# A change to a kernel

A Trainium2 kernel in raw Bass. Each change is traced through the code before it is run; then its result is given, and at the end why.

## The inputs

From the reference program:

~~~python
kernel_name = 'mk_prb_d2_jaxref_r8_184e05'
~~~

The reference program's inputs, by name, type and shape:

~~~text
L0_attn_h_t: float32 [8, 1024, 128]
L0_attn_W_DQ: float32 [128, 32]
L0_attn_b_DQ: float32 [32]
L0_attn_W_UQ: float32 [32, 1024]
L0_attn_b_UQ: float32 [1024]
L0_attn_W_DKV: float32 [128, 32]
L0_attn_b_DKV: float32 [32]
L0_attn_W_UK: float32 [32, 1024]
L0_attn_b_UK: float32 [1024]
L0_attn_W_UV: float32 [32, 1024]
L0_attn_b_UV: float32 [1024]
L0_attn_W_QR: float32 [32, 256]
L0_attn_b_QR: float32 [256]
L0_attn_W_KR: float32 [128, 32]
L0_attn_b_KR: float32 [32]
L0_attn_W_O: float32 [1024, 128]
L0_attn_b_O: float32 [128]
L0_ffn_router_w: float32 [8, 128]
L0_ffn_w_gate: float32 [8, 256, 128]
L0_ffn_w_up: float32 [8, 256, 128]
L0_ffn_w_down: float32 [8, 128, 256]
L1_attn_qkv_w: float32 [384, 128]
L1_attn_qkv_b: float32 [384]
L1_attn_proj_w: float32 [128, 128]
L1_attn_proj_b: float32 [128]
L1_ffn_router_weight: float32 [8, 128]
L1_ffn_router_bias: float32 [8]
L1_ffn_gate_up_proj: float32 [8, 512, 128]
L1_ffn_gate_up_proj_bias: float32 [8, 512]
L1_ffn_down_proj: float32 [8, 128, 256]
L1_ffn_down_proj_bias: float32 [8, 128]
~~~

## The kernel

This version passes the check below. Parts that the changes do not touch are left out, as marked.

~~~python
from contextlib import ExitStack
import numpy as np
import concourse.bass as bass
from concourse import mybir
F32 = mybir.dt.float32
F32R = mybir.dt.float32r
ALU = mybir.AluOpType
ACT = mybir.ActivationFunctionType
X = mybir.AxisListType.X
P = 128
BATCH = 8
SEQ = 1024
NT = SEQ // P
# ... lines 14 to 19 stand in the diff
SCALE = 1.0 / float(np.sqrt(DK + DR))
QUAD = P // DC
# ... lines 22 to 39 stand in the diff
NEXT_TRANSPOSE = 14
H1, D1 = 16, 8
EPS1 = 1e-6
E, F = 8, 256
# ... lines 44 to 59 left out
FLOW_OUT = 22
# ... lines 61 to 67 stand in the diff
CHUNKS = E * FH
CHUNK_SLOTS = 4
CHUNK = 2 * 2 * P
BLOCKS = (2 * SEQ + E * (P - 1)) // P
ROWS = BLOCKS * P
BLOCK_GROUPS = -(-BLOCKS // 4)
TRANSPOSE_LAG = 2
BLOCK_DOWN_LAG = 4
GATHERS = 4
# ... lines 77 to 87 stand in the diff
    t = use_of(w - lag)[1]
    return t // QUAD if t is not None and t % QUAD == QUAD - 1 else None
class Signal:
    def __init__(self, sem, per, start):
        self.sem, self.per, self.start = sem, per, start
    def at(self, b, k):
        return k if b is None else b.times(self.per) + (self.start + k)
class Sequence:
    def __init__(self, index):
        self.index = index
    def times(self, n):
        return self.index * n
def two_layer_kernel(nc, ins, out):
    with ExitStack() as ctx:
        def sb(name, shape, dt=F32):
            return ctx.enter_context(nc.sbuf_tensor(name, shape, dt))
        def signal(name, per=0, start=0):
            return Signal(ctx.enter_context(nc.semaphore(name)), per, start)
        x_in = sb("x_in", [P, NT, D])
        x_mid = sb("x_mid", [P, NT, D])
# ... lines 108 to 110 left out
        var_eps = sb("var_eps", [P, NT])
# ... lines 112 to 118 stand in the diff
        latent = sb("latent", [P, NT, DC])
# ... lines 120 to 127 stand in the diff
        w_parts = nc.dram_tensor("w_parts", (CHUNKS, P, CHUNK), F32, kind="Internal").ap()
        w_prep = q_parts[:, :, :, :].rearrange("p a b c -> p (a b c)").rearrange("p (s f h c) -> p s f h c", s=2, h=2, c=2 * P)
        room = probsT[:, :, :].rearrange("p a b -> p (a b)")
# ... lines 131 to 153 left out
        top1, top2, r_s1, r_s2 = (sb(f"top_{c}", [P, NT]) for c in "abcd")
# ... lines 155 to 157 left out
        gate_rows = nc.dram_tensor("gate_rows", (E, SEQ), F32, kind="Internal").ap()
        ffn = sb("ffn", [P, 12, BANK])
# ... lines 160 to 172 stand in the diff
        x_norm = [x_norm_first[:, :, :], probs[:, 2, :].rearrange("p (n d) -> p n d", d=D)]
        w_res = sb("w_res", [P, E, 2, 2 * F], F32R)
        w_res_flat = w_res[:, :, :, :].rearrange("p e h c -> p (e h c)")
        chosen = sb("chosen", [P, NT + 1, E])
        sorted_sb = sb("sorted_sb", [P, NT + 1, E])
# ... lines 178 to 182 left out
        before = sb("before", [P, P])
# ... lines 184 to 186 left out
        x_rows = nc.dram_tensor("x_rows", (ROWS, D), F32, kind="Internal").ap()
# ... lines 188 to 194 stand in the diff
        same_head = sb("same_head", [P, H1, D1])
# ... lines 196 to 199 left out
        b_k = sb("b_k", [P, 1])
        w_dkv = sb("w_dkv", [P, DC])
        b_dkv = sb("b_dkv", [P, DC])
        w_o = sb("w_o", [P, QUADS, D])
        b_o = sb("b_o", [P, D])
# ... lines 205 to 227 left out
        b_dq1 = prep(DC + 1, 1)
        q_rope = prep(DC + 1, H0, DR)
# ... lines 230 to 235 stand in the diff
        pool_consts = signal("pool_consts")
        prep_mm = signal("prep_mm")
        prep_sb = signal("prep_sb")
        prep_act = signal("prep_act")
        x_loaded = signal("x_loaded", 16, start=16)
        x_taken = signal("x_taken", 1)
        y_stored = signal("y_stored", 16, start=1)
        dve_step = signal("dve_step", DVE_STEPS, start=DVE_STEPS_BEFORE)
        var_ready = signal("var_ready", 2, start=1)
        rstd_ready = signal("rstd_ready", 2, start=1)
        norm_ready = signal("norm_ready", 2 * NT, start=NT)
# ... lines 247 to 254 stand in the diff
        q_high = signal("q_high", H0)
        q_ready = signal("q_ready", H0)
        scores_ready = signal("scores_ready", TILES)
        max_ready = signal("max_ready", TILES)
        exp_done = signal("exp_done", TILES)
        pT_low = signal("pT_low", TILES)
        pT_high = signal("pT_high", TILES)
        low_copied = signal("low_copied", TILES)
        high_copied = signal("high_copied", TILES)
        inv_ready = signal("inv_ready", GROUPS)
# ... lines 265 to 272 stand in the diff
        rows_zeroed = signal("rows_zeroed")
        chosen_ready = signal("chosen_ready", 1)
        prefix_mm = signal("prefix_mm", 1)
        prefix_taken = signal("prefix_taken", 1)
# ... lines 277 to 290 left out
        ys_ready = signal("ys_ready", BLOCK_GROUPS)
        ys_stored = signal("ys_stored", 16 * BLOCK_GROUPS)
        gathered = [signal(f"gathered{i}", 16 * 2 * NT // GATHERS) for i in range(GATHERS)]
# ... lines 294 to 311 left out
        h_ready = signal("h_ready", UNITS)
# ... lines 313 to 319 stand in the diff
        qk_ready = signal("qk_ready", 1)
# ... lines 321 to 347 left out
        rows = [(b_dkv, "b_DKV", DC), (b_o_in, "b_O", D), (b_qkv, "b_QKV", 3 * D), (b_proj, "b_PROJ", D),
                (b_router, "b_ROUTER", E)]
# ... lines 350 to 352 left out
        def _(sp):
# ... lines 354 to 363 left out
            sp.dma_start(x_rows[:, :].rearrange("(j p) d -> p j d", p=P), ys).then_inc(rows_zeroed.sem, 16)
            for i in range(2):
                sp.wait_ge(prep_low.sem, i + 1)
# ... lines 367 to 369 left out
            for i in range(2):
                sp.wait_ge(parts_stored[i].sem, 16)
# ... lines 372 to 375 left out
            for f in range(CHUNK_SLOTS):
                load_chunk(f)
            for index in range(BATCH):
                b = Sequence(index)
                sp.wait_ge(x_taken.sem, x_taken.at(b, 1))
                sp.dma_start(x_in[:, :, :], ins["x"][bass.ds((index + 1) % BATCH, 1), :, :].rearrange("a (n p) d -> p (a n) d", p=P)
                             ).then_inc(x_loaded.sem, 16)
                sp.wait_ge(scattered.sem, scattered.at(b, 16 * 2 * NT))
                sp.sem_inc(rows_complete.sem, 1)
                sp.dma_start(xs, x_rows[:, :].rearrange("(j p) d -> p j d", p=P)).then_inc(xs_loaded.sem, 16)
                for q in range(BLOCK_GROUPS):
                    part = group_blocks(q)
                    sp.wait_ge(ys_ready.sem, ys_ready.at(b, q + 1))
                    sp.dma_start(y_rows[part[0] * P:(part[-1] + 1) * P, :].rearrange("(j p) d -> p j d", p=P),
                                 ys[:, part[0]:part[-1] + 1, :]).then_inc(ys_stored.sem, 16)
                sp.wait_ge(gateT_ready.sem, gateT_ready.at(b, 1))
                sp.dma_start(gate_rows[:, :], gate_wT).then_inc(rows_stored.sem, 16)
                sp.wait_ge(rows_stored.sem, rows_stored.at(b, 16))
                def load_row(e):
                    if e >= GATE_SLOTS:
                        sp.wait_ge(h_ready.sem, h_ready.at(b, (e - GATE_SLOTS + 1) * UNITS_EACH))
# ... lines 397 to 400 left out
                for f in range(CHUNK_SLOTS, CHUNKS + CHUNK_SLOTS):
                    if f % FH == 0 and GATE_SLOTS <= f // FH < E:
# ... lines 403 to 409 stand in the diff
        @block.gpsimd
        def _(pool):
            nc.gpsimd.memset(minus_half[:, :], -0.5).then_inc(pool_consts.sem, 1)
            nc.gpsimd.memset(ident[:, :], 0.0).then_inc(pool_consts.sem, 1)
# ... lines 414 to 429 left out
            nc.gpsimd.memset(before[:, :], 1.0).then_inc(pool_consts.sem, 1)
# ... lines 431 to 433 left out
            nc.gpsimd.memset(probs[:, :, :], 0.0).then_inc(rows_zeroed.sem, 1)
            def inverse_deviation(b, k):
                pool.wait_ge(var_ready.sem, var_ready.at(b, k))
# ... lines 437 to 444 stand in the diff
                    for n in range(NT):
# ... lines 446 to 449 left out
                pool.wait_ge(ys_stored.sem, ys_stored.at(b, 16 * BLOCK_GROUPS))
# ... lines 451 to 483 left out
        def _(act):
# ... lines 485 to 491 left out
            def copy_xT(b, l, before, bank):
                for c in range(2):
                    act.wait_ge(normT_ready.sem, normT_ready.at(b, before + c + 1))
                    nc.scalar.copy(xT[l][:, c * BANK:(c + 1) * BANK], ps[:, bank + c, :]).then_inc(xT_ready.sem, 1)
# ... lines 496 to 499 left out
            def copy_gatesT(b):
                act.wait_ge(gateT_mm.sem, gateT_mm.at(b, 1))
                nc.scalar.copy(gate_wT, banks(4)[0:E, :]).then_inc(gateT_ready.sem, 1)
            def experts_out(b):
                for c in range(HALVES):
                    act.wait_ge(down_done.sem, down_done.at(b, UNITS))
# ... lines 506 to 515 stand in the diff
                act.wait_ge(parts_stored[i].sem, 16)
            act.wait_ge(rows_zeroed.sem, 17)
            for index in range(BATCH):
                b = Sequence(index)
                def query_high(h):
                    act.wait_ge(q_proj.sem, q_proj.at(b, h + 1))
                    nc.scalar.activation(q_parts[:, h % QUAD, 0, :], banks(2 * (h % 2)), ACT.Identity,
                                         bias=b_q[:, h:h + 1]).then_inc(q_high.sem, 1)
                def split_high():
                    act.wait_ge(xT_ready.sem, xT_ready.at(b, 2))
                    nc.scalar.copy(x_high, xT[1]).then_inc(x_high_ready.sem, 1)
                def attention_step(w):
                    t = use_of(w - T_LAG)[1]
                    if t is not None:
# ... lines 530 to 536 stand in the diff
                    if t is not None:
                        if t >= 3:
                            act.wait_ge(pT_high.sem, pT_high.at(b, t - 2))
                        g = t // QUAD
                        if g >= 2 and t % QUAD == 0:
                            act.wait_ge(inv_ready.sem, inv_ready.at(b, g - 1))
                        act.wait_ge(max_ready.sem, max_ready.at(b, t + 1))
                        nc.scalar.activation(probs[:, t % 3, :], banks(2 * (t % 2)), ACT.Exp,
                                             bias=neg_max[:, t % 4:t % 4 + 1],
                                             accum_out=row_sum[:, g % 2, t % QUAD:t % QUAD + 1]
# ... lines 547 to 559 stand in the diff
                    act.wait_ge(xsT_mm.sem, xsT_mm.at(b, q + 1))
                    nc.scalar.copy(xs_parts[0][:, 4 * P * q:4 * P * q + n], ps[:, 2, 0:n]).then_inc(xs_high_ready.sem, 1)
                tokens_high(0)
                for j in range(BLOCKS + BLOCK_DOWN_LAG):
# ... lines 564 to 571 left out
                    if 0 <= i < BLOCKS:
# ... lines 573 to 575 left out
# ... lines 576 to 582 stand in the diff
# ... lines 583 to 611 left out
        def _(dve):
# ... lines 613 to 642 left out
            def link(ins, aggregates_next=False):
                count[0] += 1
                ins.then_inc(dve_step.sem, 1)
                dve.wait_ge(dve_step.sem, dve_step.at(b, count[0]))
                if aggregates_next:
                    nc.vector.memset(spare[:, 0:1], 0.0)
            def norm_stats(x, tiles):
                for n in tiles:
                    last = nc.vector.bn_stats(stats[:, n, :], x[:, n, :])
                return last
            def norm_variance():
                for n in range(NT):
                    last = nc.vector.bn_aggr(mean_var[:, n, :], stats[:, n, :])
# ... lines 656 to 658 left out
            def norm_apply(l, x, tiles):
                for n in tiles:
# ... lines 661 to 669 stand in the diff
# ... lines 670 to 676 left out
            for index in range(BATCH):
# ... lines 678 to 693 left out
                def route_two():
# ... lines 695 to 719 left out
                    for k, (top, total) in enumerate(((top1, r_s1), (top2, r_s2))):
# ... lines 721 to 734 left out
# ... lines 735 to 741 stand in the diff
                    link(nc.vector.tensor_tensor(r_a[:, :, :], sorted_sb[:, NT, :].unsqueeze(2).to_broadcast([P, E, NT]),
                                                 steps_of_p[:, :].unsqueeze(1).to_broadcast([P, E, NT]), ALU.is_gt))
# ... lines 744 to 793 left out
                def experts_add():
                    for c in range(2):
                        dve.wait_ge(y_mm.sem, y_mm.at(b, c + 1))
                        nc.vector.tensor_tensor(
                            x_mid[:, 4 * c:4 * c + 4, :], x_mid[:, 4 * c:4 * c + 4, :],
                            ps[:, c, :].rearrange("p (n d) -> p n d", d=D), ALU.add).then_inc(y_added.sem, 1)
                route, place = route_two(), places()
                def split_low():
                    dve.wait_ge(x_high_ready.sem, x_high_ready.at(b, 1))
# ... lines 803 to 808 stand in the diff
                        nc.vector.scalar_tensor_tensor(
                            q_parts[:, h % QUAD, 1, :], banks(2 * (h % 2)), b_q[:, h:h + 1],
                            q_parts[:, h % QUAD, 0, :].bitcast(F32), ALU.add, ALU.subtract).then_inc(q_ready.sem, 1)
                    if t is not None:
                        if t >= 4:
                            dve.wait_ge(exp_done.sem, exp_done.at(b, t - 3))
# ... lines 815 to 817 left out
                    t = use_of(w - T_LAG)[1]
                    if t is not None:
# ... lines 820 to 855 stand in the diff
                        next(route)
                        nc.vector.tensor_tensor(latent[:, :, :],
# ... lines 858 to 871 stand in the diff
                    nc.vector.tensor_tensor(xs_parts[1][:, 4 * P * q:4 * P * q + n], ps[:, 2, 0:n],
                                            xs_parts[0][:, 4 * P * q:4 * P * q + n].bitcast(F32), ALU.subtract
                                            ).then_inc(xs_low_ready.sem, 1)
                def outputs(q):
                    part = group_blocks(q)
# ... lines 877 to 883 stand in the diff
# ... lines 884 to 886 left out
                        nc.vector.tensor_tensor(block_h[j % 3].rearrange("p (a c) -> p a c", a=FH),
                                                block_s[j % 3].rearrange("p (a c) -> p a c", a=FH),
                                                ps[:, j % 2, :].rearrange("p (a k c) -> p a k c", a=FH, k=2)[:, :, 1, :],
                                                ALU.mult).then_inc(block_done.sem, 1)
                    if j % 4 == 1 and j // 4 + 1 < BLOCK_GROUPS:
                        tokens_low(j // 4 + 1)
# ... lines 893 to 899 stand in the diff
                            dve.wait_ge(x_loaded.sem, x_loaded.at(b, 16))
                        last = norm_stats(x_in, (2 * k, 2 * k + 1))
# ... lines 902 to 905 left out
                    if NORM_APPLY <= j < NORM_APPLY + NT // 2:
                        k = j - NORM_APPLY
                        if k == 0:
# ... lines 909 to 932 stand in the diff
                def limits(u):
                    f = u // HALVES
# ... lines 935 to 937 left out
                    nc.vector.tensor_scalar(ffn_g[:, u % 3, :], ps[:, u % 2, :], b_gate[:, f:f + 1], LIMIT,
                                            ALU.add, ALU.min).then_inc(gate_lim.sem, 1)
                    if u >= 3:
                        dve.wait_ge(gu_done.sem, gu_done.at(b, u - 2))
                    nc.vector.tensor_scalar(ffn_u[u % 3], ps[:, 2 + u % 2, :], b_up[:, f:f + 1], 1.0 + LIMIT,
                                            ALU.add, ALU.min).then_inc(up_lim.sem, 1)
# ... lines 944 to 1042 left out
        def _(pe):
# ... lines 1044 to 1140 left out
            def chosen_experts(b, beside):
# ... lines 1142 to 1160 left out
                def turn(j):
# ... lines 1162 to 1164 left out
                    for i in range(FH):
                        mm = nc.tensor.transpose(ps[:, 3 + j % 2, i * P:(i + 1) * P], block_h[j % 3][:, i * P:(i + 1) * P],
                                                 ident[:, :])
                    mm.then_inc(hT_mm.sem, 1)
# ... lines 1169 to 1176 stand in the diff
                        mm = nc.tensor.matmul(ps[:, 5 + q % 2, (j % 4) * D:(j % 4 + 1) * D],
                                              block_hT[j % 3][:, i * P:(i + 1) * P],
                                              w_down_flat[:, bass.ds(first[j] + i * D, D)],
# ... lines 1180 to 1187 stand in the diff
# ... lines 1188 to 1200 left out
            for index in range(BATCH):
                b = Sequence(index)
                def scores(t):
                    j, n = t % QUAD, (t // QUAD) % NT
                    if t == 0:
# ... lines 1206 to 1253 stand in the diff
                                              xT[0][:, c * BANK:(c + 1) * BANK], start=True, stop=True)
                    mm.then_inc(q_proj.sem, 1)
                def attention_step(w):
                    before_h, before_t = use_of(w - 2)
                    if w == 0:
# ... lines 1259 to 1267 stand in the diff
                        queries(h)
                    if w == 0:
                        for n in range(NT):
                            mm = nc.tensor.matmul(ps[:, 5, n * DC:(n + 1) * DC], xT[0][:, n * P:(n + 1) * P],
                                                  w_dkv[:, :], start=True, stop=True)
                        mm.then_inc(latent_mm.sem, 1)
                        router(b, 0, 5, NT * DC)
                    if t is not None:
                        scores(t)
# ... lines 1277 to 1304 stand in the diff
                def flow_step(u):
# ... lines 1306 to 1423 left out
~~~

## The check

Each version is built for the chip and then run in the instruction-level simulator with its race detector on. The run must end, and the outputs must be finite and agree with the reference within bounds. A version can fail by a data race, a semaphore race, a deadlock, NaN or inf, wrong values, a read of memory that it has not written, or a refusal by the build. The simulator fills memory that was never written with NaN and refuses most reads of bytes that still belong to an earlier tile.

## Change 1, to the kernel above

~~~diff
--- before.py
+++ after.py
@@ -14,6 +14,8 @@
 D = 128
 BANK = 512
 HALVES = SEQ // BANK
+HQ = P // 2
+STRIPS = slice(0, HQ), slice(HQ, P)
 LN_EPS = 1e-5
 H0, DK, DC, DR = 8, 128, 32, 32
 KD = DC + DR
@@ -22,18 +24,19 @@
 QUADS = H0 // QUAD
 GROUPS = QUADS * NT
 TILES = GROUPS * QUAD
-STEPS = H0 + TILES
 T_LAG = 2
+QUAD_STEPS = QUAD + NT * QUAD
+TAIL_STEPS = 8
+PERIOD = QUAD_STEPS + TAIL_STEPS
 INV_LAG = 1
 VALUES_LAG = 3
-SCALES_LAG = 7
-SCALED_LAG = 8
-OUTPUT_LAG = 9
-ADDED_LAG = 10
-ROUTER_STEP = 8
-ROUTER_EXP_STEPS = (18, 20)
-GATES_STEP = QUAD + NT * QUAD + 3
-UNIT_STEP = STEPS + T_LAG
+SCALES_LAG = 6
+SCALED_LAG = 7
+OUTPUT_STEPS = (PERIOD + QUAD_STEPS + 3, PERIOD + QUAD_STEPS + 7)
+PLACES_STEP = QUAD + QUAD - 1 + SCALED_LAG
+PLACES_STEPS = 8
+ROUTER_EXP_STEPS = (6, 14)
+COMBINE_STEP = PERIOD + 16
 NORM_STATS = 8
 NORM_VAR = 13
 NORM_APPLY = 17
@@ -61,7 +64,7 @@
 FLOW_HEADS = 25
 FLOW_PROJ = 28
 DOWN_LAG = 4
-DVE_STEPS = 66
+DVE_STEPS = 60
 DVE_STEPS_BEFORE = 2
 GATE_SLOTS = 4
 UNITS_EACH = FH * HALVES
@@ -77,11 +80,9 @@
 PREP_FIRST = 2 + NT + BLOCKS
 def group_blocks(q):
     return range(4 * q, min(4 * q + 4, BLOCKS))
-def step_of(t):
-    return t + (t // (NT * QUAD) + 1) * QUAD
 def use_of(w):
-    quad, s = divmod(w, QUAD + NT * QUAD)
-    if not 0 <= w < STEPS:
+    quad, s = divmod(w, PERIOD)
+    if not 0 <= quad < QUADS or s >= QUAD_STEPS:
         return None, None
     return (quad * QUAD + s, None) if s < QUAD else (None, quad * NT * QUAD + s - QUAD)
 def group_at(w, lag):
@@ -112,7 +113,7 @@
         rstd = sb("rstd", [P, NT])
         spare = sb("spare", [P, 2])
         minus_half = sb("minus_half", [P, NT])
-        keys = sb("keys", [P, SEQ], F32R)
+        keys = sb("keys", [P, 2, BANK], F32R)
         q_parts = sb("q_parts", [P, QUAD, 2, SEQ], F32R)
         probs = sb("probs", [P, 3, SEQ])
         probsT = sb("probsT", [P, 2 * QUAD, SEQ])
@@ -120,8 +121,9 @@
         neg_max = sb("neg_max", [P, 4])
         row_sum = sb("row_sum", [P, 2, QUAD])
         inv_sum = sb("inv_sum", [P, 2, QUAD])
-        out_room = sb("out_room", [P, 2, 2, P])
-        scale_sb, o_latent = out_room[:, 0, :, :], out_room[:, 1, :, :]
+        out_room = sb("out_room", [P, BANK])
+        scale_sb = out_room[:, 0:2 * P].rearrange("p (a b) -> p a b", a=2)
+        o_latent = sb("o_latent", [P, QUADS, NT, P])
         q_flat = q_parts[:, :, :, :].rearrange("p a b c -> p (a b c)")
         x_high, x_low = q_flat[:, 4 * SEQ:5 * SEQ], q_flat[:, 5 * SEQ:6 * SEQ]
         w_split = sb("w_split", [P, CHUNK_SLOTS, 2, 2 * P], F32R)
@@ -160,13 +162,13 @@
         ffn_flat = ffn[:, :, :].rearrange("p a b -> p (a b)")
         w_raw = [v.rearrange("p (f c) -> p f c", c=2 * P) for v in (room[:, 4 * SEQ:8 * SEQ], ffn_flat[:, 0:4 * SEQ])]
         ffn_s, ffn_g, ffn_gu = ffn[:, 0:3, :], ffn[:, 3:6, :], ffn[:, 6:9, :]
-        ffn_u = [ffn[:, 9, :], ffn[:, 10, :], out_room[:, :, :, :].rearrange("p a b c -> p (a b c)")]
+        ffn_u = [ffn[:, 9, :], ffn[:, 10, :], out_room[:, :]]
         ffn_h4 = ffn[:, 11, :]
         pair_a, pair_b = (ffn[:, i, :].rearrange("p (n e j) -> p n e j", n=NT, e=E) for i in range(2))
         cmp_room = ffn[:, 2, 0:BLOCKS * E].rearrange("p (j e) -> p j e", e=E)
         block_s, block_h, block_hT = ([ffn_flat[:, (3 * i + s) * F:(3 * i + s + 1) * F] for s in range(3)] for i in range(3))
+        y_pair = ffn_flat[:, 0:2 * SEQ].rearrange("p (k n d) -> p k n d", k=2, d=D)
         xs = ffn_flat[:, 6 * BANK:6 * BANK + ROWS].rearrange("p (j d) -> p j d", d=D)
-        keys_room = ffn_flat[KD:P, 0:SEQ]
         y_T = probs[:, 0, :]
         ffn_h = [probs[:, slot, c * BANK:(c + 1) * BANK] for slot in (0, 2) for c in range(2)] + [ffn_h4]
         x_norm_first = sb("x_norm_first", [P, NT, D])
@@ -188,7 +190,6 @@
         y_rows = nc.dram_tensor("y_rows", (ROWS, D), F32, kind="Internal").ap()
         xs_parts = [q_flat[:, h * 4 * SEQ:h * 4 * SEQ + ROWS] for h in range(2)]
         ys = probs[:, :, :].rearrange("p a b -> p (a b)")[:, 0:ROWS].rearrange("p (j d) -> p j d", d=D)
-        y_pair = room[:, 5 * SEQ:7 * SEQ].rearrange("p (k n d) -> p k n d", k=2, d=D)
         ident = sb("ident", [P, P])
         ones_column = sb("ones", [P, 1])
         ones = ones_column[:, :].to_broadcast([P, P])
@@ -230,6 +231,12 @@
         absorbed = prep(DC + 1, H0, P)
         b_o_in = prep(P, D)
         ps = ctx.enter_context(nc.psum_tensor("ps", [P, 8, BANK], F32))
+        def turn_bank(t, c):
+            return 4 + (2 * t + c) % 3
+        def half_turned(t, c):
+            return ps[:, turn_bank(t, c), :].rearrange("p (k q) -> p k q", k=NT)
+        def half_of(t, c):
+            return probsT[:, t % (2 * QUAD), :].rearrange("p (k q) -> p k q", k=NT)[:, :, c * HQ:(c + 1) * HQ]
         def banks(a, n=2):
             return ps[:, a:a + n, :].rearrange("p a b -> p (a b)")
         weights_in = signal("weights_in")
@@ -247,8 +254,8 @@
         normT_ready = signal("normT_ready", 4, start=2)
         xT_ready = signal("xT_ready", 4, start=2)
         k_proj = signal("k_proj", 1, start=1)
-        keys_high = signal("keys_high", 1, start=1)
-        keys_ready = signal("keys_ready", 1, start=1)
+        keys_high = signal("keys_high", 2, start=2)
+        keys_ready = signal("keys_ready", 2, start=2)
         latent_mm = signal("latent_mm", 1)
         latent_ready = signal("latent_ready", 1)
         q_proj = signal("q_proj", H0)
@@ -265,8 +272,8 @@
         u_ready = signal("u_ready", GROUPS)
         scale_ready = signal("scale_ready", GROUPS)
         u_scaled = signal("u_scaled", GROUPS)
-        o_ready = signal("o_ready", GROUPS)
-        o_added = signal("o_added", GROUPS)
+        o_ready = signal("o_ready", 2)
+        o_added = signal("o_added", 2)
         x_high_ready = signal("x_high_ready", 1)
         x_low_ready = signal("x_low_ready", 1)
         res_high = signal("res_high")
@@ -313,7 +320,8 @@
         down_done = signal("down_done", UNITS)
         yT_ready = signal("yT_ready", 2)
         y_mm = signal("y_mm", 2)
-        y_added = signal("y_added", 4, start=1)
+        y_added = signal("y_added", 2, start=1)
+        combined = signal("combined", 2 * NT)
         qkv_mm = signal("qkv_mm", NT)
         z_ready = signal("z_ready", NT)
         sig_tanh = signal("sig_tanh", 1)
@@ -403,7 +411,7 @@
                         load_row(f // FH)
                     sp.wait_ge(gu_ready.sem, gu_ready.at(b, (f - CHUNK_SLOTS + 1) * HALVES))
                     load_chunk(f)
-                sp.wait_ge(y_added.sem, y_added.at(b, 4))
+                sp.wait_ge(y_added.sem, y_added.at(b, 2))
                 sp.dma_start(out[bass.ds(index, 1), :, :].rearrange("a (n p) d -> p (a n) d", p=P), x_mid[:, :, :]
                              ).then_inc(y_stored.sem, 16)
             sp.wait_ge(y_stored.sem, y_stored.per * BATCH + 1)
@@ -437,8 +445,14 @@
                 nc.gpsimd.tensor_tensor(rstd[:, :], var_eps[:, :], minus_half[:, :], ALU.pow
                                         ).then_inc(rstd_ready.sem, 1)
             inverse_deviation(None, 1)
+            pool.wait_ge(prep_sb.sem, PREP_FIRST + H0 + 5)
             for index in range(BATCH):
                 b = Sequence(index)
+                pool.wait_ge(y_stored.sem, y_stored.at(b, 0))
+                pool.wait_ge(x_loaded.sem, x_loaded.at(b, 0))
+                nc.gpsimd.tensor_tensor(x_mid[:, :, :], x_in[:, :, :],
+                                        b_o[:, :].unsqueeze(1).to_broadcast([P, NT, D]), ALU.add
+                                        ).then_inc(x_taken.sem, 1)
                 pool.wait_ge(pos_ready.sem, pos_ready.at(b, 1))
                 nc.gpsimd.tensor_tensor(pool_spare[:, 0:1], minus_half[:, 0:1], minus_half[:, 0:1], ALU.mult)
                 for k in range(2):
@@ -506,10 +520,9 @@
                     nc.scalar.copy(y_T[:, c * BANK:(c + 1) * BANK], ps[:, 4 + c, :]).then_inc(yT_ready.sem, 1)
             def make_keys_high(b):
                 act.wait_ge(k_proj.sem, k_proj.at(b, 1))
-                nc.scalar.activation(keys_room.bitcast(F32R), banks(6)[KD:P, :], ACT.Identity,
-                                     bias=b_k[KD:P, :])
-                nc.scalar.activation(keys[0:KD, :], banks(6)[0:KD, :], ACT.Identity, bias=b_k[0:KD, :]
-                                     ).then_inc(keys_high.sem, 1)
+                for c, rows in enumerate(STRIPS):
+                    nc.scalar.activation(keys[rows, 0, :], ps[rows, 6 + c, :], ACT.Identity, bias=b_k[rows, :]
+                                         ).then_inc(keys_high.sem, 1)
             copy_xT(None, 0, 0, 6)
             make_keys_high(None)
             for i in range(2):
@@ -530,7 +543,13 @@
                         if t >= 2 * QUAD:
                             act.wait_ge(u_ready.sem, u_ready.at(b, t // QUAD - 1))
                         act.wait_ge(pT_low.sem, pT_low.at(b, t + 1))
-                        nc.scalar.copy(probsT[:, t % (2 * QUAD), 0:BANK], ps[:, 4, :]).then_inc(low_copied.sem, 1)
+                        nc.scalar.copy(half_of(t, 0), half_turned(t, 0)).then_inc(low_copied.sem, 1)
+                    g = group_at(w, SCALES_LAG)
+                    if g is not None:
+                        if g >= 2:
+                            act.wait_ge(u_scaled.sem, u_scaled.at(b, g - 1))
+                        act.wait_ge(u_ready.sem, u_ready.at(b, g + 1))
+                        nc.scalar.copy(scale_sb[:, g % 2, :], ps[:, 7, P:2 * P]).then_inc(scale_ready.sem, 1)
                     h, t = use_of(w)
                     if h is not None:
                         query_high(h)
@@ -547,13 +566,7 @@
                                              ).then_inc(exp_done.sem, 1)
                     if w in ROUTER_EXP_STEPS:
                         router_exp(b, ROUTER_EXP_STEPS.index(w))
-                    g = group_at(w, SCALES_LAG)
-                    if g is not None:
-                        if g >= 2:
-                            act.wait_ge(u_scaled.sem, u_scaled.at(b, g - 1))
-                        act.wait_ge(u_ready.sem, u_ready.at(b, g + 1))
-                        nc.scalar.copy(scale_sb[:, g % 2, :], ps[:, 6 + g % 2, P:2 * P]).then_inc(scale_ready.sem, 1)
-                for w in range(UNIT_STEP):
+                for w in range(QUAD_STEPS + T_LAG):
                     attention_step(w)
                 def tokens_high(q):
                     n = len(group_blocks(q)) * P
@@ -576,7 +589,12 @@
                         nc.scalar.copy(block_hT[i % 3], ps[:, 3 + i % 2, 0:F]).then_inc(hT_copied.sem, 1)
                     if j % 4 == 1 and j // 4 + 1 < BLOCK_GROUPS:
                         tokens_high(j // 4 + 1)
-                    attention_step(UNIT_STEP + j)
+                    if QUAD_STEPS + T_LAG + j < PERIOD:
+                        attention_step(QUAD_STEPS + T_LAG + j)
+                for w in range(PERIOD, 2 * PERIOD):
+                    if w == PERIOD + QUAD:
+                        act.wait_ge(ys_stored.sem, ys_stored.at(b, 16 * BLOCK_GROUPS))
+                    attention_step(w)
                 copy_xT(b, 1, 0, 4)
                 split_high()
                 router_exp(b, 2)
@@ -661,9 +679,11 @@
                     nc.vector.tensor_scalar(x_norm[l][:, n, :], x[:, n, :], mean_var[:, n, 0:1], rstd[:, n:n + 1],
                                             ALU.subtract, ALU.mult).then_inc(norm_ready.sem, 1)
             def make_keys():
-                dve.wait_ge(keys_high.sem, keys_high.at(b, 1))
-                nc.vector.scalar_tensor_tensor(keys[KD:P, :], banks(6)[KD:P, :], b_k[KD:P, :], keys_room,
-                                               ALU.add, ALU.subtract).then_inc(keys_ready.sem, 1)
+                for c, rows in enumerate(STRIPS):
+                    dve.wait_ge(keys_high.sem, keys_high.at(b, c + 1))
+                    nc.vector.scalar_tensor_tensor(keys[rows, 1, :], ps[rows, 6 + c, :], b_k[rows, :],
+                                                   keys[rows, 0, :].bitcast(F32), ALU.add, ALU.subtract
+                                                   ).then_inc(keys_ready.sem, 1)
             nc.vector.memset(spare[:, 1:2], 0.0).then_inc(y_added.sem, 1)
             dve.wait_ge(x_loaded.sem, 16)
             link(norm_stats(x_in, range(NT)), aggregates_next=True)
@@ -735,7 +755,7 @@
                         yield
                 def places():
                     dve.wait_ge(prefix_mm.sem, prefix_mm.at(b, 1))
-                    nc.vector.tensor_copy(sorted_sb[:, :, :].rearrange("p n e -> p (n e)"), ps[:, 4, 0:(NT + 1) * E]
+                    nc.vector.tensor_copy(sorted_sb[:, :, :].rearrange("p n e -> p (n e)"), ps[:, 7, 2 * P:2 * P + (NT + 1) * E]
                                           ).then_inc(prefix_taken.sem, 1)
                     dve.wait_ge(prefix_taken.sem, prefix_taken.at(b, 1))
                     yield
@@ -803,6 +823,13 @@
                     nc.vector.tensor_tensor(x_low, xT[1], x_high.bitcast(F32), ALU.subtract
                                             ).then_inc(x_low_ready.sem, 1)
                 def attention_step(w):
+                    g = group_at(w, SCALED_LAG)
+                    if g is not None:
+                        dve.wait_ge(scale_ready.sem, scale_ready.at(b, g + 1))
+                        if w == PLACES_STEP:
+                            next(place)
+                        nc.vector.tensor_tensor(o_latent[:, g // NT, g % NT, :], ps[:, 7, 0:P],
+                                                scale_sb[:, g % 2, :], ALU.mult).then_inc(u_scaled.sem, 1)
                     h, t = use_of(w)
                     if h is not None:
                         dve.wait_ge(q_high.sem, q_high.at(b, h + 1))
@@ -820,36 +847,42 @@
                         if t >= 2 * QUAD:
                             dve.wait_ge(u_ready.sem, u_ready.at(b, t // QUAD - 1))
                         dve.wait_ge(pT_high.sem, pT_high.at(b, t + 1))
-                        nc.vector.tensor_copy(probsT[:, t % (2 * QUAD), BANK:SEQ], ps[:, 5, :]
-                                              ).then_inc(high_copied.sem, 1)
-                    if ROUTER_STEP <= w < GATES_STEP:
+                        nc.vector.tensor_copy(half_of(t, 1), half_turned(t, 1)).then_inc(high_copied.sem, 1)
+                    if 0 < w < PLACES_STEP - 1 or PLACES_STEP + PLACES_STEPS <= w < QUAD_STEPS:
                         next(route, None)
-                    if GATES_STEP < w < STEPS:
+                    if PLACES_STEP <= w < PLACES_STEP + PLACES_STEPS:
                         next(place, None)
                         next(place, None)
+                    if COMBINE_STEP <= w < COMBINE_STEP + 2 * NT:
+                        n, choice = divmod(w - COMBINE_STEP, 2)
+                        if choice == 0:
+                            dve.wait_ge(x_taken.sem, x_taken.at(b, 1))
+                            dve.wait_ge(gathered[n * GATHERS // NT].sem,
+                                        gathered[n * GATHERS // NT].at(b, 16 * 2 * NT // GATHERS))
+                        else:
+                            dve.wait_ge(combined.sem, combined.at(b, 2 * n + 1))
+                        nc.vector.scalar_tensor_tensor(x_mid[:, n, :], y_pair[:, choice, n, :],
+                                                       (r_s1, r_s2)[choice][:, n:n + 1], x_mid[:, n, :],
+                                                       ALU.mult, ALU.add).then_inc(combined.sem, 1)
                     g = group_at(w, INV_LAG)
                     if g is not None:
                         if g >= 2:
                             dve.wait_ge(u_ready.sem, u_ready.at(b, g - 1))
                         dve.wait_ge(exp_done.sem, exp_done.at(b, (g + 1) * QUAD))
                         nc.vector.reciprocal(inv_sum[:, g % 2, :], row_sum[:, g % 2, :]).then_inc(inv_ready.sem, 1)
-                    g = group_at(w, SCALED_LAG)
-                    if g is not None:
-                        if g >= 2:
-                            dve.wait_ge(o_ready.sem, o_ready.at(b, g - 1))
-                        dve.wait_ge(scale_ready.sem, scale_ready.at(b, g + 1))
-                        nc.vector.tensor_tensor(o_latent[:, g % 2, :], ps[:, 6 + g % 2, 0:P],
-                                                scale_sb[:, g % 2, :], ALU.mult).then_inc(u_scaled.sem, 1)
-                    g = group_at(w, ADDED_LAG)
-                    if g is not None:
-                        n = g % NT
-                        if g >= NT:
-                            dve.wait_ge(o_added.sem, o_added.at(b, g - NT + 1))
-                        dve.wait_ge(o_ready.sem, o_ready.at(b, g + 1))
-                        nc.vector.tensor_tensor(x_mid[:, n, :], x_mid[:, n, :],
-                                                ps[:, 6 + g % 2, 2 * P:3 * P], ALU.add
+                    if w - 1 in OUTPUT_STEPS:
+                        c = OUTPUT_STEPS.index(w - 1)
+                        if c == 0:
+                            dve.wait_ge(combined.sem, combined.at(b, 2 * NT))
+                        dve.wait_ge(o_ready.sem, o_ready.at(b, c + 1))
+                        nc.vector.tensor_tensor(x_mid[:, 4 * c:4 * c + 4, :], x_mid[:, 4 * c:4 * c + 4, :],
+                                                ps[:, 6 + c, :].rearrange("p (n d) -> p n d", d=D), ALU.add
                                                 ).then_inc(o_added.sem, 1)
-                for w in range(UNIT_STEP):
+                        dve.wait_ge(o_added.sem, o_added.at(b, c + 1))
+                        last = norm_stats(x_mid, range(4 * c, 4 * c + 4))
+                        if c == 1:
+                            link(last, aggregates_next=True)
+                for w in range(QUAD_STEPS + T_LAG):
                     attention_step(w)
                     if w == 0:
                         dve.wait_ge(latent_mm.sem, latent_mm.at(b, 1))
@@ -858,14 +891,6 @@
                                                 ps[:, 5, 0:NT * DC].rearrange("p (n c) -> p n c", c=DC),
                                                 b_dkv[:, :].unsqueeze(1).to_broadcast([P, NT, DC]), ALU.add
                                                 ).then_inc(latent_ready.sem, 1)
-                    if w == 10:
-                        dve.wait_ge(y_stored.sem, y_stored.at(b, 0))
-                        nc.vector.tensor_tensor(x_mid[:, :, :], x_in[:, :, :],
-                                                b_o[:, :].unsqueeze(1).to_broadcast([P, NT, D]), ALU.add
-                                                ).then_inc(x_taken.sem, 1)
-                        dve.wait_ge(x_taken.sem, x_taken.at(b, 1))
-                    if w == GATES_STEP:
-                        assert next(route, "end") == "end"
                 def tokens_low(q):
                     n = len(group_blocks(q)) * P
                     dve.wait_ge(xs_high_ready.sem, xs_high_ready.at(b, q + 1))
@@ -877,7 +902,7 @@
                     dve.wait_ge(ys_mm.sem, ys_mm.at(b, q + 1))
                     nc.vector.tensor_copy(ys[:, part[0]:part[-1] + 1, :].rearrange("p j d -> p (j d)"),
                                           ps[:, 5 + q % 2, 0:len(part) * D]).then_inc(ys_ready.sem, 1)
-                assert next(place, "end") == "end"
+                assert next(route, "end") == "end" and next(place, "end") == "end"
                 tokens_low(0)
                 for j in range(BLOCKS + BLOCK_DOWN_LAG + 1):
                     if j < BLOCKS:
@@ -893,7 +918,8 @@
                     i = j - BLOCK_DOWN_LAG - 1
                     if i >= 0 and (i % 4 == 3 or i == BLOCKS - 1):
                         outputs(i // 4)
-                    attention_step(UNIT_STEP + j)
+                    if QUAD_STEPS + T_LAG + j < PERIOD:
+                        attention_step(QUAD_STEPS + T_LAG + j)
                     if NORM_STATS <= j < NORM_STATS + NT // 2:
                         k = j - NORM_STATS
                         if k == 0:
@@ -909,24 +935,8 @@
                             dve.wait_ge(scattered.sem, scattered.at(b, 16 * 2 * NT))
                             dve.wait_ge(rstd_ready.sem, rstd_ready.at(b, 1))
                         norm_apply(0, x_in, (2 * k, 2 * k + 1))
-                dve.wait_ge(o_added.sem, o_added.at(b, GROUPS))
-                for i in range(GATHERS):
-                    tiles = range(i * NT // GATHERS, (i + 1) * NT // GATHERS)
-                    dve.wait_ge(gathered[i].sem, gathered[i].at(b, 16 * 2 * NT // GATHERS))
-                    for n in tiles:
-                        last = nc.vector.scalar_tensor_tensor(x_mid[:, n, :], y_pair[:, 0, n, :], r_s1[:, n:n + 1],
-                                                              x_mid[:, n, :], ALU.mult, ALU.add)
-                    link(last)
-                    for n in tiles:
-                        last = nc.vector.scalar_tensor_tensor(x_mid[:, n, :], y_pair[:, 1, n, :], r_s2[:, n:n + 1],
-                                                              x_mid[:, n, :], ALU.mult, ALU.add)
-                    if i % 2 == 1:
-                        last.then_inc(y_added.sem, 1)
-                        dve.wait_ge(y_added.sem, y_added.at(b, i // 2 + 1))
-                    else:
-                        link(last)
-                    last = norm_stats(x_mid, tiles)
-                link(last, aggregates_next=True)
+                for w in range(PERIOD, 2 * PERIOD + 1):
+                    attention_step(w)
                 norm_variance()
                 dve.wait_ge(rstd_ready.sem, rstd_ready.at(b, 2))
                 norm_apply(1, x_mid, range(NT))
@@ -1169,8 +1179,6 @@
                 def down(j):
                     q = j // 4
                     pe.wait_ge(hT_copied.sem, hT_copied.at(b, j + 1))
-                    if j == 4:
-                        pe.wait_ge(o_added.sem, o_added.at(b, GROUPS - 1))
                     if j % 4 == 0 and q >= 2:
                         pe.wait_ge(ys_ready.sem, ys_ready.at(b, q - 1))
                     for i in range(FH):
@@ -1180,8 +1188,8 @@
                                               start=(i == 0), stop=(i == FH - 1))
                     if j % 4 == 3 or j == BLOCKS - 1:
                         mm.then_inc(ys_mm.sem, 1)
-                pe.wait_ge(low_copied.sem, low_copied.at(b, TILES))
-                pe.wait_ge(high_copied.sem, high_copied.at(b, TILES))
+                pe.wait_ge(low_copied.sem, low_copied.at(b, NT * QUAD))
+                pe.wait_ge(high_copied.sem, high_copied.at(b, NT * QUAD))
                 pe.wait_ge(blocks_ready.sem, blocks_ready.at(b, 1))
                 first = {}
                 tokens(0)
@@ -1206,48 +1214,65 @@
                         pe.wait_ge(keys_ready.sem, keys_ready.at(b, 0))
                     if n == 0:
                         pe.wait_ge(q_ready.sem, q_ready.at(b, (t // (NT * QUAD)) * QUAD + j + 1))
-                    for c in range(HALVES):
-                        for part in range(2):
-                            mm = nc.tensor.matmul(ps[:, 2 * (t % 2) + c, :], q_parts[:, j, part, n * P:(n + 1) * P],
-                                                  keys[:, c * BANK:(c + 1) * BANK], start=(part == 0),
-                                                  stop=(part == 1))
+                    for part, (q, k) in enumerate(((0, 0), (0, 1), (1, 0))):
+                        for c, rows in enumerate(STRIPS):
+                            mm = nc.tensor.matmul(ps[:, 2 * (t % 2) + c, :], q_parts[rows, j, q, n * P:(n + 1) * P],
+                                                  keys[rows, k, :], start=(part == 0), stop=(part == 2))
                     mm.then_inc(scores_ready.sem, 1)
                 def transpose_probs(t):
                     pe.wait_ge(exp_done.sem, exp_done.at(b, t + 1))
-                    for c, (copied, done) in enumerate(((low_copied, pT_low), (high_copied, pT_high))):
-                        if t >= 1:
-                            pe.wait_ge(copied.sem, copied.at(b, t))
-                        if t == 0 and c == 1:
-                            pe.wait_ge(latent_ready.sem, latent_ready.at(b, 1))
-                        if t == NT * QUAD:
-                            pe.wait_ge(prefix_taken.sem, prefix_taken.at(b, 1))
-                        for i in range(4):
-                            k = 4 * c + i
-                            mm = nc.tensor.transpose(ps[:, 4 + c, i * P:(i + 1) * P],
-                                                     probs[:, t % 3, k * P:(k + 1) * P], ident[:, :])
-                        mm.then_inc(done.sem, 1)
+                    if t == 0:
+                        pe.wait_ge(latent_ready.sem, latent_ready.at(b, 1))
+                    if t == NT * QUAD:
+                        pe.wait_ge(ys_ready.sem, ys_ready.at(b, BLOCK_GROUPS))
+                    if t >= 1:
+                        pe.wait_ge(low_copied.sem, low_copied.at(b, t))
+                    if t >= 2:
+                        pe.wait_ge(high_copied.sem, high_copied.at(b, t - 1))
+                    for k in range(NT):
+                        for c, done in enumerate((pT_low, pT_high)):
+                            rows = STRIPS[c]
+                            mm = nc.tensor.transpose(ps[:, turn_bank(t, c), k * HQ:(k + 1) * HQ],
+                                                     probs[rows, t % 3, k * P:(k + 1) * P], ident[rows, rows])
+                            if k == NT - 1:
+                                mm.then_inc(done.sem, 1)
                 def values(g, i):
                     if i == 0:
                         pe.wait_ge(low_copied.sem, low_copied.at(b, (g + 1) * QUAD))
                         pe.wait_ge(high_copied.sem, high_copied.at(b, (g + 1) * QUAD))
-                        if g >= 2:
-                            pe.wait_ge(o_added.sem, o_added.at(b, g - 1))
-                    for k in range(4 * i, 4 * i + 4):
+                        if g >= 1:
+                            pe.wait_ge(u_scaled.sem, u_scaled.at(b, g))
+                    for k in range(2 * i, 2 * i + 2):
                         for j in range(QUAD):
-                            nc.tensor.matmul(ps[DC * j:DC * (j + 1), 6 + g % 2, 0:P], latent[:, k, :],
+                            nc.tensor.matmul(ps[DC * j:DC * (j + 1), 7, 0:P], latent[:, k, :],
                                              probsT[:, (g % 2) * QUAD + j, k * P:(k + 1) * P],
                                              start=(k == 0), stop=(k == NT - 1))
-                    if i == 1:
+                    if g == 0 and i == NT // 2 - 1:
+                        pe.wait_ge(chosen_ready.sem, chosen_ready.at(b, 1))
+                        counts = 2 * P + (NT + 1) * E
+                        nc.tensor.matmul(ps[:, 7, 2 * P:counts], before[:, :],
+                                         chosen[:, :, :].rearrange("p n e -> p (n e)"), start=True, stop=False)
+                        for m in range(NT):
+                            mm = nc.tensor.matmul(ps[:, 7, 2 * P + (m + 1) * E:counts], ones,
+                                                  chosen[:, m, :].unsqueeze(1).to_broadcast([P, NT - m, E]),
+                                                  start=False, stop=(m == NT - 1))
+                        mm.then_inc(prefix_mm.sem, 1)
+                    if i == NT // 2 - 1:
                         pe.wait_ge(inv_ready.sem, inv_ready.at(b, g + 1))
                         for j in range(QUAD):
-                            mm = nc.tensor.matmul(ps[DC * j:DC * (j + 1), 6 + g % 2, P:2 * P],
+                            mm = nc.tensor.matmul(ps[DC * j:DC * (j + 1), 7, P:2 * P],
                                                   inv_sum[:, g % 2, j:j + 1].to_broadcast([P, DC]), ident[:, :],
                                                   start=True, stop=True)
                         mm.then_inc(u_ready.sem, 1)
-                def output(g):
-                    pe.wait_ge(u_scaled.sem, u_scaled.at(b, g + 1))
-                    nc.tensor.matmul(ps[:, 6 + g % 2, 2 * P:3 * P], o_latent[:, g % 2, :], w_o[:, g // NT, :],
-                                     start=True, stop=True).then_inc(o_ready.sem, 1)
+                def output(c):
+                    pe.wait_ge(u_scaled.sem, u_scaled.at(b, GROUPS - 1 + c))
+                    if c == 0:
+                        pe.wait_ge(high_copied.sem, high_copied.at(b, TILES))
+                    for n in range(4 * c, 4 * c + 4):
+                        for quad in range(QUADS):
+                            mm = nc.tensor.matmul(ps[:, 6 + c, (n % 4) * P:(n % 4 + 1) * P], o_latent[:, quad, n, :],
+                                                  w_o[:, quad, :], start=(quad == 0), stop=(quad == QUADS - 1))
+                    mm.then_inc(o_ready.sem, 1)
                 def queries(h):
                     for c in range(HALVES):
                         mm = nc.tensor.matmul(ps[:, 2 * (h % 2) + c, :], w_q[:, h, :],
@@ -1259,9 +1284,9 @@
                         pe.wait_ge(y_added.sem, y_added.at(b, 0))
                     elif w == 1:
                         pass
-                    elif w < STEPS and before_h is not None:
+                    elif before_h is not None:
                         pe.wait_ge(q_ready.sem, q_ready.at(b, before_h + 1))
-                    elif w < STEPS:
+                    elif before_t is not None:
                         pe.wait_ge(exp_done.sem, exp_done.at(b, before_t + 1))
                     h, t = use_of(w)
                     if h is not None:
@@ -1277,28 +1302,21 @@
                     t = use_of(w - T_LAG)[1]
                     if t is not None:
                         transpose_probs(t)
-                    if w == GATES_STEP:
-                        pe.wait_ge(low_copied.sem, low_copied.at(b, NT * QUAD))
-                        pe.wait_ge(high_copied.sem, high_copied.at(b, NT * QUAD))
-                        pe.wait_ge(chosen_ready.sem, chosen_ready.at(b, 1))
-                        nc.tensor.matmul(ps[:, 4, 0:(NT + 1) * E], before[:, :],
-                                         chosen[:, :, :].rearrange("p n e -> p (n e)"), start=True, stop=False)
-                        for m in range(NT):
-                            mm = nc.tensor.matmul(ps[:, 4, (m + 1) * E:(NT + 1) * E], ones,
-                                                  chosen[:, m, :].unsqueeze(1).to_broadcast([P, NT - m, E]),
-                                                  start=False, stop=(m == NT - 1))
-                        mm.then_inc(prefix_mm.sem, 1)
-                    g = group_at(w, OUTPUT_LAG)
-                    if g is not None:
-                        output(g)
-                    for i in range(2):
-                        g = group_at(w, VALUES_LAG + 2 * i)
+                    if w in OUTPUT_STEPS:
+                        output(OUTPUT_STEPS.index(w))
+                    for i in range(NT // 2):
+                        g = group_at(w, VALUES_LAG + i)
                         if g is not None:
                             values(g, i)
-                for w in range(UNIT_STEP):
+                def attention_tail(j):
+                    if QUAD_STEPS + T_LAG + j < PERIOD:
+                        attention_step(QUAD_STEPS + T_LAG + j)
+                for w in range(QUAD_STEPS + T_LAG):
                     attention_step(w)
-                pe.wait_ge(exp_done.sem, exp_done.at(b, TILES))
-                chosen_experts(b, lambda j: attention_step(UNIT_STEP + j))
+                pe.wait_ge(exp_done.sem, exp_done.at(b, NT * QUAD))
+                chosen_experts(b, attention_tail)
+                for w in range(PERIOD, 2 * PERIOD):
+                    attention_step(w)
                 transpose_norm(b, 1, 4)
                 pe.wait_ge(xT_ready.sem, xT_ready.at(b, 2))
                 router(b, 1, 4, 0)
~~~

### Trace

1. Hunks in order.
- Constants: HQ=64, STRIPS 0:64 and 64:128, QUAD_STEPS=36, PERIOD=44, new lags, OUTPUT_STEPS=(83,87), PLACES_STEP=14, COMBINE_STEP=60, DVE_STEPS 66→60.
- `use_of`: two quads, 44 steps apart, with the experts between them.
- Buffers: `keys` [P,2,512], `out_room` [P,512], `o_latent` [P,2,8,128], `y_pair` moved into `ffn_flat[:,0:2048]`, `keys_room` removed.
- Helpers: `turn_bank` (banks 4–6), `half_turned`, `half_of`.
- Semaphores: keys_* per 2, o_* per 2, y_added per 2, new `combined`.
- SP: final wait y_added 2.
- Pool: makes `x_mid` and increments `x_taken`.
- ACT: keys in strips, copies, scale copy from bank 7, ys_stored wait.
- DVE: keys, places from bank 7, combine, output add.
- PE: three-part scores, half transposes, values and counts in bank 7, outputs in banks 6 and 7, two loops.

2. Step numbers. `use_of(0..3)` gives h=0..3; 4..35 give t=0..31; 36..43 nothing; 44..47 give h=4..7; 48..79 give t=32..63. At w=88 the quotient is 2, so nothing; a negative w gives quotient −1, so nothing. Group 7 ends at w=35: values at 38–41, scale copy 41, product 42, all below 44. Group 15 ends at 79: values 82–85, scale 85, product 86. No step falls off an end.

3. Keys. `ps[rows, 6 + c, :]` takes partitions 0:64 of bank 6 and 64:128 of bank 7. Does the upper half hold keys? The old code took `banks(6)[KD:P, :]` as a second copy with `b_k[KD:P, :]`, so yes. DVE waits `keys_high.at(b, c + 1)`; for None that is 1 and 2, and start=2 matches two increments. When DVE reads bank 6 ACT is on bank 7, so no collision arises. All DVE operands start in one quadrant.

4. Scores. The terms are high·high, high·low, low·high. Strip 0 writes bank 2(t%2), strip 1 the next bank. The Trainium skill's PSUM page forbids two row tiles in one bank at once; here the banks differ, and each bank's chain has one start and one stop. Contraction over 64 rows suffices because both halves of `q_parts` carried the same query for the old stacked keys.

5. Transposes. Banks: t=0: 4,5; t=1: 6,4; t=2: 5,6; t=3: 4,5. Is a bank overwritten before its copy? At t=1 bank 4 held low 0: `low_copied.at(b, 1)`. At t=2 bank 5 held high 0: `high_copied.at(b, 1)`; bank 6 held low 1: `low_copied.at(b, 2)`. At t=3 bank 4 held high 1, covered by high_copied 2. Later steps repeat this modulo 3. At t=0 `latent_ready` covers bank 5; at t=32 the banks are 5,6, and `ys_ready.at(b, BLOCK_GROUPS)` covers both. Bank 4 at t=33 was read as hT, and `down` waited hT_copied.

6. Layout. Output [128 keys, 64 queries] at k*64 is copied to columns k*128+c*64. `values` reads `k*P:(k+1)*P`, so queries come in order. ACT and DVE write disjoint 64-column blocks.

7. Bank 7. Values quadrants start at k==0 and stop at k==7. Counts start only at `g == 0 and i == 3`, after the value chains close, so the clearing of bits harms no open chain; the nine count matmuls run unbroken. ACT copies columns 128:256 after u_ready, DVE waits scale_ready, reads counts through `next(place)`, then columns 0:128. PE's next group waits `u_scaled.at(b, g)`. The removed prefix_taken wait is thus covered by u_scaled 1.

8. Could PE at w=13 hang on `chosen_ready`? DVE has called route once at w=0 and twelve times at w=1..12, and router_exp 0 runs at ACT step 6. Route's body is left out, so whether thirteen calls reach chosen is not visible. The same holds for its total of 27 calls and for place's 17 before the end asserts.

9. Steady cycle: PE w+1 values need DVE w+1's first product, which needs ACT w's scale copy, which needs PE w's last matmul. That runs forward; no cycle.

10. `x_taken` moved to Pool, while DVE reads `x_in` in norm_apply. Can SP overwrite `x_in` early? For index≥1, Pool waits `y_stored.at(b, 0)`, which follows the earlier sequence's y_added, after that sequence's norm_apply on DVE. For index 0, SP first waits `prep_low` and `parts_stored`. ACT issues `copy_xT(None...)`, which depends on all norm tiles, before its `range(2)` preparation. Those bodies are left out; the printed order is consistent with closure. `x_mid` itself is free once the store ends, and `x_loaded.at(b, 0)` is 16(index+1).

11. `y_pair` overlays block_s, block_h and most of block_hT, plus ffn rows 0–3. Pool gathers after `ys_stored.at(b, 16 * BLOCK_GROUPS)`, which follows the last down product. The reads end at w=75, before DVE writes ffn_g or releases gate_lim for ffn_s. The 23 blocks give ROWS=2944, so xs occupies 3072–6015, disjoint.

12. Other aliases: xs_parts overlay q_parts. Quad 2 queries write them after q_proj, which PE issues after all block matmuls; the TensorE page gives program order to matmul completion. ys overlays probs; ACT waits ys_stored at w=48 before the first exp. Queries 4 and 5 have no wait from `use_of(42)`, `use_of(43)`; their banks were drained: banks 0 and 1 feed the last transposed blocks, and hT_copied precedes the last down. xT[0] is replaced only after layer 1's copy, since that copy uses counts before=0.

13. Combine: each choice 1 waits `combined` 2n+1, the first waits x_taken and its gather. Output 0 adds after combined 16. PE output 0 at w=83 needs u_scaled 15 (group 14, DVE w=82) and high_copied 64, so bank 6 is free. Output 1 needs u_scaled 16. DVE w=88 is reached by `range(PERIOD, 2 * PERIOD + 1)`.

14. Links. The old ending held 4+2+1=7 links, the new one 1; 66−6=60. y_added is now raised twice, by experts_add, and SP waits 2.

15. Space: o_latent adds 8·1024 bytes less 1 KiB freed nowhere else; correction, out_room stays 2 KiB, so growth is the full 8 KiB. Left-out allocations prevent a total.

16. Weighing: no printed line leads to a fault. The riskiest new access is the three-bank transposition ring, closed by `low_copied.at(b, t)` and `high_copied.at(b, t - 1)`. The remaining doubt is the left-out route and places step counts, which could stall PE at w=13 or trip an assert, and the 8 KiB. The forecast is a pass.

Verdict before the run: it passes the check (chance of passing: 75 in 100).

### Result

The version failed with a data race.

~~~text
RaceCondition: Single-core race (core 0)
WRITE(x_in) without proper synchronization with prior op READ(x_in) which is DVE instruction #92, but this WRITE is only synchronized with DVE instructions through #91. The current op is SDMA packets on HWDGE queue of SP (qSPDynamicHW) engines 0,1,2,3,4,5,6,7,8,9,10,11,12,13,14,15 (#35 on engine 0).
Prior Instruction I-8255 : DVE TensorScalarPtr wait:S[rstd_ready]>=1 out=[dt.float32@x_norm_first_set:[[1024, 128], [1, 128]]] in=[dt.float32@x_in_set:[[1024, 128], [1, 128]], dt.float32@mean_var_set:[[16, 128], [1, 1]], dt.float32@rstd_set:[[8, 128], [1, 1]]] op0=AluOpType.subtract reverse0=False op1=AluOpType.mult reverse1=False apply_transpose=False is_tensor_scalar_addr=False is_scalar_tensor_tensor=False is_tensor_tensor_scan=False negate_second_output=False  update:S[norm_ready]++1
Current Instruction I-94 :  SP DMACopy wait:S[x_taken]>=1 out=[dt.float32@x_in_set:[[1024, 128], [128, 8], [1, 128]]] in=[dt.float32@in_x_set+131072:[[128, 128], [16384, 8], [1, 128]]] queue=qSPDynamicHW mode=Copy oob_is_err=True cce_op=AluOpType.bypass single_packet=False ant_dge_precooked=True  update:S[x_loaded]+=16
~~~

## Trying a fix

The message has SP's refill of `x_in` overwrite what DVE #92 still reads. #92 subtracts the mean into `x_norm_first`, so it is a `norm_apply` tile, and it raises `norm_ready`. SP waits for `x_taken` 1 and is ordered only through DVE #91, likely the variance work behind `rstd_ready`. The change moved `x_taken` from DVE at w=10, behind the normalisation in queue order, to Pool, which waits for no such tile. Step 10 asked about this for index 0 but rested on left-out order that gives no such wait. The refill needs every `x_in` normalisation finished: `norm_ready.at(b, 0)` is 8 at index 0 and 24 at index 1. A wait at the DMA guards exactly the overwriting access and leaves Pool's work on `x_mid` alone. Later sequences already have this order through `y_stored`.

~~~diff
--- before.py
+++ after.py
@@ -387,4 +387,5 @@
                 b = Sequence(index)
                 sp.wait_ge(x_taken.sem, x_taken.at(b, 1))
+                sp.wait_ge(norm_ready.sem, norm_ready.at(b, 0))
                 sp.dma_start(x_in[:, :, :], ins["x"][bass.ds((index + 1) % BATCH, 1), :, :].rearrange("a (n p) d -> p (a n) d", p=P)
                              ).then_inc(x_loaded.sem, 16)
~~~

At index 0 the eight counted increments precede the refill. The next normalisation of `x_in` waits for `x_loaded` from that refill, so no uncounted increment can race with the wait. At later indices the count was reached before `y_stored`, so no cycle forms. No buffer or semaphore is added. The failure came at the first refill, so most of the changed schedule is unproved and a second fault may still show, though a pass is more likely. Chance of passing: 80 in 100.

The patched version passed the check.

The run confirms that the refill of `x_in` lacked an order after the opening normalisations, and that the one wait supplies it; the patched version was not run on a chip. The patch cures the fault and undoes nothing of the change. At later indices the wait is already met. The same wait on Pool before the `x_mid` add would also serve, but would order that add behind the eight tiles too, which it does not need. Calling #91 the variance work leans on left-out lines, as the try's "likely" admits.

## Why change 1 failed

Rule, from the message: a write needs an ordering with every earlier read of the bytes that it replaces. In the passing kernel the add at `if w == 10:` raised `x_taken` behind the opening `norm_apply` in DVE's in-order queue, so that one count covered both readers.

The Trainium skill's architecture page calls unsynchronised access a real hazard, so a chip is exposed too: a late DVE read would normalise the next sequence's data. Whether its timing would let that happen is not run.

The trace in hindsight. Step 10 went wrong. It asked the right question, "Can SP overwrite `x_in` early?", and answered index ≥ 1 soundly through `y_stored`. For index 0 it leaned on `prep_low`, `parts_stored` and ACT's `copy_xT(None, 0, 0, 6)` coming before ACT's `range(2)` loop, then wrote "the printed order is consistent with closure". No printed increment was shown to carry the eight DVE reads to SP; consistency was taken for an ordering. The step also called ACT's `range(2)` loop a preparation with a left-out body. Its body is printed and is only `act.wait_ge(parts_stored[i].sem, 16)`, so it puts ACT behind the stores and orders nothing of SP behind `copy_xT`.

The diff and the printed kernel show enough to leave it open: none of the waits Pool gains names `norm_ready`, and `norm_ready` starts at `NT`, so eight `norm_apply` reads precede the loop. Step 16 then dropped this doubt, named the transposition ring as the riskiest access and wrote "no printed line leads to a fault", which is false: the `x_taken` increment that moves to Pool is printed. Its other doubts, the step counts of `route` and `place` and the space, did not stop the patched version.

To carry over. When an increment that frees a buffer moves to another engine, list every reader that the old engine's program order covered and find what orders each of them now; one wait may cover several. Do it for the first loop trip separately, where the waits that protect later trips may be met by the setup alone.
